# A change to a kernel

A Trainium2 kernel in raw Bass. Each change is traced through the code before it is run; then its result is given, and at the end why.

## The inputs

From the reference program:

~~~python
kernel_name = 'mk_gps_d1_gnn_r16_95bb1b'
~~~

The reference program's inputs, by name, type and shape:

~~~text
x: float32 [3125, 256]
src: int32 [100000]
dst: int32 [100000]
edge_attr_16: float32 [100000, 16]
L0_gnn_W_l: float32 [256, 256]
L0_gnn_b_l: float32 [256]
L0_gnn_W_r: float32 [256, 256]
L0_gnn_b_r: float32 [256]
L0_gnn_W_e: float32 [256, 16]
L0_gnn_att: float32 [4, 64]
L0_gnn_bias: float32 [256]
L0_mix_Wq: float32 [4, 256, 256]
L0_mix_Wk: float32 [4, 256, 256]
L0_mix_Wv: float32 [4, 256, 256]
L0_mix_Wo: float32 [4, 256, 256]
L0_mix_bo: float32 [4, 256]
L0_mix_ln1_g: float32 [4, 256]
L0_mix_ln1_b: float32 [4, 256]
L0_mix_W1: float32 [4, 256, 1024]
L0_mix_b1: float32 [4, 1024]
L0_mix_W2: float32 [4, 1024, 256]
L0_mix_b2: float32 [4, 256]
L0_mix_ln2_g: float32 [4, 256]
L0_mix_ln2_b: float32 [4, 256]
L0_ffn_Wr: float32 [256, 8]
L0_ffn_W1s: float32 [256, 1024]
L0_ffn_b1s: float32 [1024]
L0_ffn_W2s: float32 [1024, 256]
L0_ffn_b2s: float32 [256]
L0_ffn_W1p: float32 [8, 256, 1024]
L0_ffn_b1p: float32 [8, 1024]
L0_ffn_W2p: float32 [8, 1024, 256]
L0_ffn_b2p: float32 [8, 256]
~~~

## The kernel

This version passes the check below. Parts that the changes do not touch are left out, as marked.

~~~python
from contextlib import ExitStack
import numpy as np
import concourse.bass as bass
from concourse import mybir
F32 = mybir.dt.float32
I32 = mybir.dt.int32
U32 = mybir.dt.uint32
ALU = mybir.AluOpType
ACT = mybir.ActivationFunctionType
AX = mybir.AxisListType
N, D = 3125, 256
P = 125
# ... lines 13 to 20 left out
EXPERTS = 8
E, ED = 100000, 16
TE = 128
# ... lines 24 to 31 left out
IG = 4
BSTEPS = 7
BI = IG * BSTEPS
# ... lines 35 to 38 left out
STEPS = NB * BSTEPS
RING = 2 * BSTEPS
ROUNDS = STEPS // RING
CH = -(-IG * STEPS // 128)
ITEMS = 128 * CH
RI = IG * RING
STAGED = RI * (ROUNDS + 2)
ZSLOTS = NT * D // (IG * GD)
EARLY = 4
LTS = BSTEPS
# ... lines 49 to 75 left out
def layer_norm(v, s, tag, n, src, dst, st, mv, ve, rstd):
    v.sem_inc(s[tag + "_seen"], 1)
# ... lines 78 to 81 left out
def norm_scales(v, s, tag, n, st, mv, ve):
    v.wait_ge(s[tag + "_stats"], GT * n + GT)
    v.sem_inc(s[tag + "_seen"], 1)
# ... lines 85 to 110 left out
def row(x, g, j):
    return x[:, g * GT + j, :] if isinstance(g, int) else x[:, bass.ds(g * GT + j, 1), :].rearrange("p a d -> p (a d)")
def picked(a, l):
    if isinstance(l, int):
        return a[l]
    return a[bass.ds(l, 1)].rearrange("a b c -> (a b) c" if len(a.shape) == 3 else "a b -> (a b)")
def mixer(nc, s, XS, KK, ident, w, x, xn_d, sums_d, xx_d, ln1, scale0, HT, wide, kept, next_w, next_wr, next_b1):
    with ExitStack() as c:
# ... lines 119 to 180 left out
        def _(sp):
# ... lines 182 to 196 left out
            sp.sem_inc(s["m_ln1_w"], 32)
# ... lines 198 to 219 left out
        def _(p):
# ... lines 221 to 227 left out
            def group(a, g):
                return a[:, g * GT:(g + 1) * GT, :] if isinstance(g, int) else a[:, bass.ds(g * GT, GT), :]
            def parts_of(g):
                rows = slice(g * GN, (g + 1) * GN) if isinstance(g, int) else bass.ds(g * GN, GN)
# ... lines 232 to 234 left out
            def summed(g, n):
                p.wait_ge(s["m_parts"], 48 * n + 48)
                p.sem_inc(s["m_seen"], 1)
# ... lines 238 to 241 left out
                p.sem_inc(s["m_seen"], 1)
# ... lines 243 to 246 left out
            def next_parts(g):
                p.wait_ge(s["m_xx"], 16 * g)
                p.sem_inc(s["m_seen"], 1)
# ... lines 250 to 283 left out
        def _(pe):
            def cols(g, j):
                return slice((g * GT + j) * P, (g * GT + j + 1) * P) if isinstance(g, int) else bass.ds((g * GT + j) * P, P)
# ... lines 287 to 504 left out
        def _(v):
# ... lines 506 to 519 left out
            def group_cols(g):
                return lambda k: HT[:, k, g * GN:(g + 1) * GN] if isinstance(g, int) else HT[:, k, bass.ds(g * GN, GN)]
# ... lines 522 to 552 left out
            def add_rows(l, g, base, parity, n):
                v.wait_ge(s["m_biased"], 2 * NG * l + n + 1)
                v.sem_inc(s["m_bias_seen"], 1)
                added(l, g, base, parity, range(GT))
            def biased(l, g, which):
                x = XS[:, g * GT:(g + 1) * GT, :] if isinstance(g, int) else XS[:, bass.ds(g * GT, GT), :]
# ... lines 559 to 564 left out
            def added_with_stats(l, g, base, parity, n):
                v.wait_ge(s["m_biased"], 2 * NG * l + n + 1)
                v.sem_inc(s["m_bias_seen"], 1)
                for j in range(GT + 1):
                    if j < GT:
                        added(l, g, base, parity, (j,))
                    if j:
                        v.wait_ge(s["m_o_out"], PER_O * l + base + j + 2)
                        v.sem_inc(s["m_ln_seen"], 1)
# ... lines 574 to 577 left out
            for name, k in (("m_t_out", 1), ("m_o_out", 2), ("m_gelu", 2)):
                v.sem_inc(s[name], k)
            for g in range(2):
                if g:
                    v.wait_ge(s["m_ln_out"], GT)
                    v.sem_inc(s["m_ln_out"], GT)
# ... lines 584 to 588 left out
            v.sem_inc(s["m_ln_out"], 2 * GT)
            v.wait_ge(s["m_first_out"], 2 * GT)
            v.sem_inc(s["m_ln_out"], 2 * GT)
            def ln1_out(l, g, ln=ln1):
                out_transposed(PER_T * l + FILL_LN1[g], group_cols(g), ln)
            def layer(l, last):
                def q_out(g):
                    out_transposed(PER_T * l + FILL_Q[g], group_cols(g))
                def k_less(g):
                    if g == 0:
                        v.wait_ge(s["m_kmax_rows"], l + 1)
                        v.sem_inc(s["m_k_seen"], 1)
# ... lines 601 to 657 left out
                v.sem_inc(s["m_bias_seen"], 1)
# ... lines 659 to 715 left out
def graph_attention(nc, s, zone, XS, ident, x, xn_d, g, sums_d, scratch, ln1, ln1_of, scale0):
    key_d, dl_d, eat_d, ea_d, xl_d, wl_d, tl_d, breaks_d, any_d = (scratch[n] for n in ("key", "dl", "eat", "ea", "xl", "wl", "tl", "breaks", "any"))
    by_head = lambda a: a.rearrange("p (h d) -> p h d", h=GH)
    with ExitStack() as keep:
# ... lines 720 to 722 left out
        SRCX = kept("g_srcx", [TE, ITEMS], I32)
        DLX = kept("g_dlx", [TE, ITEMS])
        WP = kept("g_wp", [1, ITEMS // IG], I32)
# ... lines 726 to 728 left out
        with ExitStack() as c:
# ... lines 730 to 765 left out
            wf = sb("i_wf", [1, ITEMS // IG, 2])
# ... lines 767 to 866 left out
            def _(p):
# ... lines 868 to 887 left out
                for k in range(CH):
                    at = bass.IndirectOffsetOnAxis(ap=tile_i[:, k:k + 1], axis=0)
                    p.indirect_dma_start(out=src_i[:, k, :], out_offset=None, in_=g["src"], in_offset=at).then_inc(s["i_src" if k else "i_src0"], 16)
                    p.indirect_dma_start(out=dst_i[:, k, :], out_offset=None, in_=g["dst"], in_offset=at).then_inc(s["i_dst"], 16)
# ... lines 892 to 894 left out
                    elif k == 1:
                        at = bass.IndirectOffsetOnAxis(ap=tile_i[:, 0:1], axis=0)
                        p.indirect_dma_start(out=eaT[:, :], out_offset=None, in_=g["eaT"], in_offset=at).then_inc(s["i_ea"], 16)
                        p.indirect_dma_start(out=ea[:, :], out_offset=None, in_=g["ea"], in_offset=at).then_inc(s["i_ea"], 16)
# ... lines 899 to 913 left out
                for n in range(IG * EARLY):
                    p.indirect_dma_start(out=zone[:, n * GD:(n + 1) * GD], out_offset=None, in_=xl_d,
                                         in_offset=bass.IndirectOffsetOnAxis(ap=SRCX[:, n:n + 1], axis=0)).then_inc(s["g_early"], 16)
                p.wait_ge(s["g_early"], 16 * IG * EARLY)
# ... lines 918 to 1084 left out
                        v.wait_ge(s["i_inside"], 1)
                        v.scalar_tensor_tensor(out=ok[:, 0, :, :], in0=dl[:, :, :], scalar=0.0, in1=ok[:, 1, :, :], op0=ALU.is_ge, op1=ALU.mult).then_inc(s["i_inside"], 1)
                    elif w == 5:
                        v.wait_ge(s["i_inside"], 2)
                        v.tensor_tensor(ok[:, 0, :, :], ok[:, 0, :, :], dst_f[:, :, :], ALU.mult).then_inc(s["i_key"], 1)
                    elif w == FLAGS:
                        v.wait_ge(s["i_beside"], 32)
                    if 1 <= w - TURNS < CH:
                        rows_turned(w - TURNS)
                    if FLAGS <= w < FLAGS + 2:
                        b = beside[w - FLAGS]
                        v.tensor_tensor(b, b, ok[:, 0, :, :], ALU.not_equal).then_inc(s["i_unlike"], 1)
                    elif FLAGS + 2 <= w < FLAGS + 4:
                        n = w - FLAGS - 2
                        v.wait_ge(s["i_unlike"], n + 1)
                        v.tensor_scalar(beside[n], beside[n], LOW, None, ALU.mult).then_inc(s["i_breaks"], 1)
                    elif FLAGS + 4 <= w < FLAGS + 6:
                        n = w - FLAGS - 4
                        v.wait_ge(s["i_breaks"], n + 1)
                        v.tensor_reduce(anyb[:, n, :], beside[n], AX.X, ALU.min).then_inc(s["i_any"], 1)
                for w in range(NW):
                    v.wait_ge(s["p_lr"], NW + w + 1)
                    v.tensor_tensor(XRW[0:WN, w, :], pP[0:WN, w % 4, 0:GD], blr[:, 1, :], ALU.add).then_inc(s["p_xr"], 1)
                    between(w)
                v.wait_ge(s["i_any_turned"], 1)
                v.tensor_copy(anyT[:, :], pN[0:2 * CH, 0:128]).then_inc(s["i_anyT"], 1)
        with ExitStack() as mid:
            ACC = mid.enter_context(nc.sbuf_tensor("g_acc", [WN, NW, MW], F32))
            with ExitStack() as c:
                def sb(name, shape, dt=F32):
                    return c.enter_context(nc.sbuf_tensor(name, shape, dt))
                ring = sb("a_g", [TE, RING - ZSLOTS, IG, GD])
                LT = sb("a_lt", [128, LTS, IG, TE])
                DB = sb("a_db", [WN, 2, IG, TE])
                IX = sb("a_ix", [TE, 2, BI], I32)
                R = sb("a_r", [TE, IG, GD])
                AX_ = sb("a_alpha", [TE, 2, GH, BP])
                BR = sb("c_breaks", [CP, 2, 2, TE])
                ANY = sb("c_any", [1, 2, 2, GH, BP])
                FB = sb("c_fb", [CP, 2, TE])
                PC = sb("c_pc", [CP, 2, TE])
                ST = sb("c_state", [1, 2, 2, CP + 1])
                IN = sb("c_init", [CP, 2])
                PCX = sb("c_pcx", [TE, 2, BI, GH, 2])
                fade = sb("c_fade", [1, GH])
                one = sb("c_one", [1, 1])
                low = sb("c_low", [1, GH])
                minus = sb("c_minus", [1, GH])
                M = sb("b_m", [TE, 2, IG, MW])
                OH = sb("b_oh", [TE, 2, IG, WN])
                TIX = sb("a_tix", [RI, 1], I32)
                STG = sb("a_stage", [RI, 2, ED * TE])
                node = sb("a_node", [128, 1])
                nodes = sb("b_nodes", [TE, WN])
                pS = c.enter_context(nc.psum_tensor("a_pS", [128, IG, 512], F32))
                pM = c.enter_context(nc.psum_tensor("b_pM", [128, 2, 512], F32))
                pA = c.enter_context(nc.psum_tensor("c_pA", [128, 512], F32))
                pY = c.enter_context(nc.psum_tensor("c_pY", [128, 512], F32))
                block = c.enter_context(nc.Block())
                TILES_AT, GATHER_AT, STORE_AT = 0, 2, 5
                def by_item(row):
                    return row.rearrange("p (h i) -> p h i", h=GH)
                def gathered(k):
                    if k < ZSLOTS:
                        return zone[:, k * IG * GD:(k + 1) * IG * GD].rearrange("p (i d) -> p i d", i=IG)
                    return ring[:, k - ZSLOTS, :, :]
                def rounds(eng, slot):
                    for t in range(RING):
                        slot(0, 0, t)
                    with nc.Fori(1, ROUNDS, engines=[eng.engine], head_slot={eng.engine: 0}) as i:
                        base = eng.snap(RING * i)
                        for t in range(RING):
                            slot(i, base, t)
                def tail(slot):
                    for t in range(ADD):
                        slot(ROUNDS, STEPS, t)
                def wait(eng, name, base, c):
                    if not isinstance(base, int) or base + c > 0:
                        eng.wait_ge(s[name], base + c)
                def exists(base, t, k):
# ... lines 1165 to 1172 stand in the diff
                        return tau, t // BSTEPS == 0, 2 * i if t // BSTEPS == 0 else 2 * i + 1
                    n = 2 * i + t // BSTEPS
                    return (tau, t // BSTEPS == 0, n) if 1 <= n <= NB else (None, None, None)
                def four(base, c):
                    at = IG * (base + c)
                    return slice(at, at + IG) if isinstance(at, int) else bass.ds(at, IG)
                @block.sync
                def _(sp):
                    def sources(i, par, batch):
                        at = batch * BI
                        at = slice(at, at + BI) if isinstance(at, int) else bass.ds(at, BI)
                        sp.dma_start(IX[:, par, :], SRCX[:, at]).then_inc(s[f"a_ix{par}"], 16)
                    def nodes_of(base, c, k):
                        sp.dma_start(DB[:, k, :, :], dl_d[four(base, c), :].rearrange("i e -> (i e)").unsqueeze(0).broadcast_to([WN, IG * TE])
                                     .rearrange("p (i e) -> p i e", i=IG)).then_inc(s[f"a_db{k}"], 16)
                    def attributes_of(base, c, k):
                        sp.dma_start(LT[WN:128, k, :, :], eat_d[four(base, c), :].rearrange("i (c e) -> c i e", c=ED)).then_inc(s[f"a_eat{k}"], 16)
                    def breaks_of(batch, par):
                        at = batch * BI
                        at = slice(at, at + BI) if isinstance(at, int) else bass.ds(at, BI)
                        for h in range(GH):
                            sp.dma_start(BR[h * BP:h * BP + BI, par, :, :], breaks_d[at, :].rearrange("i (n e) -> i n e", n=2)).then_inc(s[f"c_breaks{par}"], 16)
                        for n in range(2):
                            sp.dma_start(ANY[0:1, par, n, :, 1 - n:1 - n + BI],
                                         any_d[n:n + 1, at].unsqueeze(1).broadcast_to([1, GH, BI])).then_inc(s[f"c_breaks{par}"], 16)
                    nodes_of(0, 0, 0)
                    attributes_of(0, 0, 0)
                    sources(0, 0, 0)
                    nodes_of(0, 1, 1)
                    for k in range(1, 4):
                        attributes_of(0, k, k)
                    nodes_ahead, attributes_ahead = 3, 4
                    sp.wait_ge(s["a_const"], 7)
                    def staged(i):
                        at = RI * i + 2 * RI
                        return slice(at, at + RI) if isinstance(at, int) else bass.ds(at, RI)
                    def slot(i, base, t):
                        if exists(base, t, 0) and t == TILES_AT:
                            wait(sp, "s_gathered", 32 * i, 0)
                            sp.dma_start(TIX[:, :], tl_d[staged(i)].unsqueeze(1)).then_inc(s["s_tiles"], 16)
                        elif exists(base, t, 0) and t == STORE_AT:
                            sp.wait_ge(s["s_gathered"], 32 * i + 32)
                            sp.dma_start(eat_d[staged(i), :], STG[:, 0, :]).then_inc(s["s_staged"], 16)
                            sp.dma_start(ea_d[staged(i), :], STG[:, 1, :]).then_inc(s["s_staged"], 16)
                        elif exists(base, t, 0) and t == RING - attributes_ahead:
                            wait(sp, "s_staged", 32 * i, 0)
                        if exists(base, t, 0):
                            if t % BSTEPS == 0:
                                wait(sp, "a_scored1", base, t)
                                sources(i, 1 - t // BSTEPS, 2 * i + t // BSTEPS + 1)
                            wait(sp, "a_onehot", base, t + 1)
                            nodes_of(base, t + 2, t % 2)
                            wait(sp, "a_scored1", base, t - 2)
                            attributes_of(base, t + attributes_ahead, (t + attributes_ahead) % LTS)
                            if t % BSTEPS == 2:
                                breaks_of(2 * i + t // BSTEPS, t // BSTEPS)
                        if exists(base, t, -WEIGH):
                            wait(sp, "b_summed1", base, t - WEIGH - 1)
                            sp.dma_start(M[:, t % 2, :, EA0:EA0 + ED], ea_d[four(base, t - WEIGH), :].rearrange("i (e c) -> e i c", c=ED)).then_inc(s[f"b_ea{t % 2}"], 16)
                    rounds(sp, slot)
                    tail(slot)
                    sp.wait_ge(s["s_staged"], 32 * ROUNDS)
                    for k in range(2):
                        sp.wait_ge(s[f"a_db{k}"], 16 * (STEPS // 2 + 1))
                        sp.wait_ge(s[f"a_ix{k}"], 16 * (NB // 2 + 1 - k))
                    for k in range(LTS):
                        sp.wait_ge(s[f"a_eat{k}"], 16 * (STEPS // LTS + (k < attributes_ahead)))
                @block.gpsimd
                def _(p):
                    p.iota(node[:, :], pattern=[[0, 1]], base=0, channel_multiplier=1, allow_small_or_imprecise_dtypes=True).then_inc(s["a_const"], 1)
                    p.iota(nodes[:, :], pattern=[[1, WN]], base=0, channel_multiplier=0, allow_small_or_imprecise_dtypes=True).then_inc(s["a_const"], 1)
                    def slot(i, base, t):
                        if t == GATHER_AT:
                            p.wait_ge(s["s_tiles"], 16 * i + 16)
                            wait(p, "s_staged", 32 * i, 0)
                            p.sem_inc(s["a_seen"], 1)
                            for n, a in enumerate((g["eaT"], g["ea"])):
                                p.indirect_dma_start(out=STG[:, n, :], out_offset=None, in_=a,
                                                     in_offset=bass.IndirectOffsetOnAxis(ap=TIX[:, 0:1], axis=0)).then_inc(s["s_gathered"], 16)
                        if t % BSTEPS == 0:
                            p.wait_ge(s[f"a_ix{t // BSTEPS}"], 16 * i + 16)
                            p.sem_inc(s["a_seen"], 1)
                        if at_start(i) and t < EARLY:
                            return
                        wait(p, "b_weighed", base, t + 1 - RING)
                        p.sem_inc(s["a_seen"], 1)
                        for j in range(IG):
                            n = IG * (t % BSTEPS) + j
# ... lines 1261 to 1268 stand in the diff
                    def slot(i, base, t):
                        scoring, summing = exists(base, t, 0), exists(base, t, -SUM)
                        tau, odd, n = chain_of(i, t)
                        par = 1 if odd else 0
                        lt = LT[:, t % LTS, :, :]
                        def window_rows(h, ws):
                            return XRW[:, bass.ds(ws[h], 1), :].rearrange("p a d -> p (a d)")
                        def scores_of_first(ws):
                            wait(pe, "a_gated0", base, t)
                            for j in (0, 1):
                                o = pS[0:TE, j, 0:GD]
                                pe.matmul(o, lt[:, j, :], window_rows(0, ws), start=True, stop=False)
                                ins = pe.matmul(o, ident[:, :], gathered(t)[:, j, :], start=False, stop=True)
                            ins.then_inc(s["a_scored0"], 1)
                        def scores_of_second(ws):
                            wait(pe, "a_filled", base, t + 1)
                            for j in (2, 3):
                                ins = pe.matmul(pS[0:TE, j, 0:GD], lt[:, j, :], window_rows(1, ws), start=False, stop=True, skip_group_check=True)
                            ins.then_inc(s["a_scored1"], 1)
                        def sums(h):
                            b = (t - SUM) % 2
                            wait(pe, f"b_added{h}", base, t - SUM)
                            for j in (2 * h, 2 * h + 1):
                                ins = pe.matmul(pM[0:WN, h, 0:MW], OH[:, b, j, :], M[:, b, j, :], start=(j == 2 * h), stop=(j == 2 * h + 1))
                            ins.then_inc(s[f"b_summed{h}"], 1)
                        if scoring:
                            both = pe.value_load(WP[0:1, (slice(base + t, base + t + 1) if isinstance(base, int) else bass.ds(base + t, 1))],
                                                 min_val=0, max_val=1023)
                            ws = [pe.snap(both & 31).with_bounds(min_val=0, max_val=NW - 1), pe.snap(both >> 5).with_bounds(min_val=0, max_val=NW - 1)]
# ... lines 1298 to 1304 stand in the diff
                            pe.transpose(pA[0:CP, 0:TE], AX_[:, par, :, :].rearrange("p h i -> p (h i)"), ident[:, :]).then_inc(s["c_turned"], 1)
                        elif tau == 3:
                            pe.wait_ge(s["c_p"], n)
                            pe.wait_ge(s["c_cl"], n)
                            for d in range(2):
                                ins = pe.transpose(pY[0:TE, 256 + d * CP:256 + (d + 1) * CP], PC[:, d, :], ident[0:CP, 0:CP])
                            ins.then_inc(s["c_back"], 1)
                        if scoring:
                            scores_of_second(ws)
                        if tau == 1:
                            pe.wait_ge(s["c_rowscan"], n)
                            for d in range(2):
                                ins = pe.matmul(pY[0:CP, 240 + d:241 + d], ST[0:1, par, d, d:d + CP], one[:, :], start=True, stop=True)
                            ins.then_inc(s["c_cols"], 1)
                        if summing:
                            ts = (t - SUM) % RING
                            wait(pe, "b_weighed", base, t - SUM + 1)
                            if i is ROUNDS and t - 1 < WEIGH:
                                pe.wait_ge(s["b_shared"], t)
                            wait(pe, "b_onehot", base, t - SUM + 1)
                            pe.wait_ge(s[f"b_ea{(t - SUM) % 2}"], 112 * (i if t >= SUM else i - 1) + 16 * (ts // 2) + 16)
                            sums(0)
                        if tau == 0:
                            pe.wait_ge(s["c_scan"], n)
                            wait(pe, "c_pcx", n, -1)
                            rows = [by_item(pY[0:1, d * CP:(d + 1) * CP]) for d in range(2)]
                            eye = by_item(ident[0:CP, 0:CP])[:, :, 0:BI]
                            pe.matmul(rows[0][:, :, 1:], FB[:, 0, TE - 1:TE], eye, start=True, stop=True)
                            pe.matmul(rows[0][:, :, 0], one[:, :], by_item(ST[0:1, 1 - par, 0, 0:CP])[:, :, BI], start=True, stop=True)
                            pe.matmul(rows[1][:, :, BI], one[:, :], low[:, :], start=True, stop=True)
                            pe.matmul(rows[1][:, :, 0:BI], FB[:, 1, 0:1], eye, start=True, stop=True).then_inc(s["c_rows"], 1)
                        if summing:
                            sums(1)
                        if tau == 2:
                            pe.wait_ge(s["c_diff"], n)
                            pe.matmul(pA[0:1, 0:GH], FB[:, 0, 0:1], by_item(ident[0:CP, 0:CP])[:, :, 0], start=True, stop=True).then_inc(s["c_new"], 1)
                        elif tau == 4:
                            pe.wait_ge(s["c_fade"], n)
                            row = OH[0:1, (t - SUM) % 2, 0, :]
                            pe.matmul(pA[0:WN, 0:GH], row, fade[:, :], start=True, stop=False)
                            pe.matmul(pA[0:WN, 0:GH], row, minus[:, :], start=False, stop=True).then_inc(s["c_scale"], 1)
                    for j in (2, 3):
                        ins = pe.matmul(pS[0:TE, j, 0:GD], ident[:, :], XRW[:, 0, :], start=True, stop=True)
                    ins.then_inc(s["a_opened"], 1)
                    pe.wait_ge(s["a_const"], 7)
                    rounds(pe, slot)
                    tail(slot)
                @block.scalar
                def _(a):
                    def slot(i, base, t):
                        tau, odd, n = chain_of(i, t)
# ... lines 1356 to 1362 stand in the diff
                            a.wait_ge(s["c_back"], n)
                            a.activation(PCX[:, par, :, :, :].rearrange("p i h d -> p d h i"),
                                         pY[0:TE, 256:256 + 2 * CP].rearrange("p (d h i) -> p d h i", d=2, h=GH)[:, :, :, 0:BI], ACT.Copy).then_inc(s["c_pcx"], 1)
                            a.wait_ge(s["c_pcx"], n)
                        elif tau == 4:
                            a.wait_ge(s["c_less"], n)
                            a.activation(fade[:, :], fade[:, :], ACT.Exp).then_inc(s["c_fade"], 1)
                        if exists(base, t, -WEIGH):
                            ts = (t - WEIGH) % RING
                            of, m = PCX[:, ts // BSTEPS, :, :, :], M[:, t % 2, :, :]
                            first = IG * (ts % BSTEPS)
                            wait(a, "b_summed1", base, t - WEIGH - 1)
                            a.activation(m[:, :, 0:GD].rearrange("p i (h d) -> p i h d", h=GH)[:, :, :, HD:GW], of[:, first:first + IG, :, :], ACT.Copy)
                            for j in range(IG if exists(base, t, 0) else IG // 2):
                                for h in range(GH):
                                    part = slice(h * GW, h * GW + HD)
                                    ins = a.activation(m[:, j, part], gathered(ts)[:, j, part], ACT.Copy, scale=of[:, first + j, h, 0:1])
                            ins.then_inc(s["b_weighed"], 1)
                        if tau == 2:
                            a.wait_ge(s["c_diff"], n)
                            a.activation(PC[:, 0, :], FB[:, 1, :], ACT.Exp).then_inc(s["c_p"], 1)
                    a.wait_ge(s["a_opened"], 1)
                    rounds(a, slot)
                    tail(slot)
                @block.vector
                def _(v):
                    v.memset(M[:, :, :, MW - 1:MW], 1.0).then_inc(s["a_const"], 1)
                    v.memset(ST[:, :, :, :], LOW)
                    v.memset(AX_[:, :, :, :], 0.0)
                    v.memset(BR[:, :, :, :], 0.0)
                    v.memset(ANY[:, :, :, :, :], LOW).then_inc(s["a_const"], 1)
                    v.memset(one[:, :], 1.0).then_inc(s["a_const"], 1)
                    v.memset(low[:, :], LOW).then_inc(s["a_const"], 1)
                    v.memset(minus[:, :], -1.0).then_inc(s["a_const"], 1)
                    v.wait_ge(s["a_const"], 7)
                    flat = ACC[:, :, :].rearrange("p w m -> p (w m)")
                    CLEARED = (2, 3, 4, 5, 6, 9, 10)
                    CLEAR_W = NW // len(CLEARED)
                    def onehot(i, t):
                        k = t % 2
                        v.wait_ge(s[f"a_db{k}"], 112 * i + 16 * (t // 2) + 16)
                        v.tensor_scalar(LT[0:WN, t % LTS, :, :], DB[:, k, :, :], node[0:WN, 0:1], None, ALU.is_equal).then_inc(s["a_onehot"], 1)
                    def slot(i, base, t):
                        scoring, adding, weighing = exists(base, t, 0), exists(base, t, -ADD), exists(base, t, -WEIGH)
                        tau, odd, n = chain_of(i, t)
                        par = 1 if odd else 0
                        scores = pA[0:CP, 0:TE]
                        def gate(h):
                            wait(v, f"a_scored{h}", base, t + 1)
                            v.scalar_tensor_tensor(out=R[:, 2 * h:2 * h + 2, :], in0=pS[0:TE, 2 * h:2 * h + 2, 0:GD], scalar=0.0,
                                                   in1=attx[:, :].unsqueeze(1).broadcast_to([TE, 2, GD]), op0=ALU.max, op1=ALU.mult).then_inc(s[f"a_gated{h}"], 1)
                        def add(h, at):
                            wait(v, f"b_summed{h}", base, t - ADD + 1)
                            wait(v, f"b_added{1 - h}", base, t - ADD + h)
                            w = flat[:, bass.ds(at[h].with_bounds(min_val=0, max_val=(NW - 1) * MW), MW)]
                            v.tensor_tensor(w, w, pM[0:WN, h, 0:MW], ALU.add).then_inc(s[f"b_added{h}"], 1)
                        if adding:
                            q = base + (t - ADD)
                            both = v.value_load(WP[0:1, (slice(q, q + 1) if isinstance(q, int) else bass.ds(q, 1))], min_val=0, max_val=1023)
                            at = [v.snap((both & 31) * MW), v.snap((both >> 5) * MW)]
                        if tau == 5:
                            v.wait_ge(s["c_scale"], n)
                            wait(v, "b_added1", base, t - ADD)
                            w = flat[:, bass.ds(at[0].with_bounds(min_val=0, max_val=(NW - 1) * MW), GD)].rearrange("p (h d) -> p h d", h=GH)[:, :, 0:HD + 1]
                            v.scalar_tensor_tensor(out=w, in0=pA[0:WN, 0:GH].unsqueeze(2).broadcast_to([WN, GH, HD + 1]), scalar=1.0,
                                                   in1=w, op0=ALU.add, op1=ALU.mult).then_inc(s["c_faded"], 1)
                            if not scoring:
                                v.wait_ge(s["c_faded"], n)
                        if at_start(i) and t in CLEARED:
                            at_w = CLEAR_W * CLEARED.index(t)
                            v.memset(ACC[:, at_w:at_w + CLEAR_W, :], 0.0).then_inc(s["b_zeroed"], 1)
                        elif at_start(i) and t == ADD:
                            v.wait_ge(s["b_zeroed"], len(CLEARED))
                        if scoring and tau == 5:
                            onehot(i + (t + 1) // RING, (t + 1) % RING)
                            v.wait_ge(s["c_faded"], n)
                        if adding:
                            add(0, at)
                        if scoring and tau != 5:
                            onehot(i + (t + 1) // RING, (t + 1) % RING)
# ... lines 1443 to 1460 left out
                        if weighing and not scoring:
                            ts = (t - WEIGH) % RING
                            first = IG * (ts % BSTEPS) + 2
                            v.wait_ge(s["c_pcx"], (STEPS + t - WEIGH) // BSTEPS + 1)
                            wait(v, "b_summed1", base, t - WEIGH - 1)
                            heads_of = lambda r: r.rearrange("p i (h d) -> p i h d", h=GH)[:, :, :, 0:HD]
                            v.tensor_tensor(heads_of(M[:, t % 2, 2:4, 0:GD]), heads_of(gathered(ts)[:, 2:4, :]),
                                            PCX[:, ts // BSTEPS, first:first + 2, :, 0:1].broadcast_to([TE, 2, GH, HD]), ALU.mult).then_inc(s["b_shared"], 1)
                        if weighing:
                            wait(v, "b_summed1", base, t - WEIGH - 1)
                            v.tensor_tensor(OH[:, t % 2, :, :], nodes[:, :].unsqueeze(1).broadcast_to([TE, IG, WN]),
                                            DLX[:, four(base, t - WEIGH)].unsqueeze(2).broadcast_to([TE, IG, WN]), ALU.is_equal).then_inc(s["b_onehot"], 1)
                        if tau == 1:
# ... lines 1474 to 1476 left out
                            v.sem_inc(s["c_seen"], 1)
# ... lines 1478 to 1485 left out
                        if scoring:
                            wait(v, "a_gated1", base, t + 1)
                            i0 = IG * (t % BSTEPS)
                            v.tensor_reduce(AX_[:, t // BSTEPS, :, i0:i0 + IG].rearrange("p h i -> p i h"), R[:, :, :].rearrange("p i (h d) -> p i h d", h=GH),
# ... lines 1490 to 1674 left out
def experts(nc, s, XS, NR, ident, w, out, nr_d, y_d, HT, wide, kept, wr, b1):
    with ExitStack() as c:
# ... lines 1677 to 1722 left out
        before = room[:, :].rearrange("p (b e) -> p b e", e=EXPERTS)
# ... lines 1724 to 1747 left out
        def landed(b, h):
            if not isinstance(b, int):
                return 16 * b + (32 if h == 0 else 16)
            return 16 * sum(len(tiles_in(a)) for a in range(h, b + 1, 2))
# ... lines 1752 to 1769 left out
        def _(sp):
# ... lines 1771 to 1773 left out
            def free(G):
                sp.wait_ge(s["f_gelu"], FC * G - FC + 4)
                sp.sem_inc(s["f_seen"], 1)
            def load_b2(b, h):
                e = sp.value_load(table[0:1, 0, (slice(b, b + 1) if isinstance(b, int) else bass.ds(b, 1))], min_val=0, max_val=EXPERTS - 1)
                sp.wait_ge(s["f_drained"], 2 * (FIRST + b))
                sp.sem_inc(s["f_seen"], 1)
# ... lines 1781 to 1786 left out
            def load_w1(b, h):
                e = sp.value_load(table[0:1, 0, (slice(b, b + 1) if isinstance(b, int) else bass.ds(b, 1))], min_val=0, max_val=EXPERTS - 1)
# ... lines 1789 to 1800 left out
            for h in range(2):
                sp.wait_ge(s[f"f_y{h}"], landed(BLOCKS - 2 + h, h))
# ... lines 1803 to 1819 left out
        def _(p):
# ... lines 1821 to 1842 left out
            def fetch(b, h):
                p.wait_ge(s["f_xgt"], b + 1)
                for r, c in enumerate(tiles_in(b)):
                    p.indirect_dma_start(out=XG[:, h, r, :], out_offset=None, in_=rows_of,
                                         in_offset=bass.IndirectOffsetOnAxis(ap=get[:, c:c + 1], axis=0)).then_inc(s[f"f_xg{h}"], 16)
            def store(b, h):
                for r, c in enumerate(tiles_in(b)):
                    p.wait_ge(s["f_drained"], 2 * (FIRST + b) + (4 if single(b) else 3 + r))
                    p.indirect_dma_start(out=y_d, out_offset=bass.IndirectOffsetOnAxis(ap=put[:, c:c + 1], axis=0),
                                         in_=Y[:, h, r, :], in_offset=None).then_inc(s[f"f_y{h}"], 16)
# ... lines 1853 to 1858 left out
            for h in range(2):
                p.wait_ge(s[f"f_y{h}"], landed(BLOCKS - 2 + h, h))
        @block.tensor
        def _(pe):
# ... lines 1863 to 1909 left out
            def rows_block(b, h):
                e8 = pe.value_load(table[0:1, 1, (slice(b, b + 1) if isinstance(b, int) else bass.ds(b, 1))],
                                   min_val=0, max_val=(EXPERTS - 1) * FC)
                rows(FIRST + b, h, 1 if single(b) else 2, 128, lambda f: w2[:, bass.ds(e8 + f, 1), :].rearrange("p a d -> p (a d)"),
                     2 if single(b) else 1)
            def turn(b, h):
                pe.wait_ge(s["f_xgt"], b + 1)
                pe.wait_ge(s[f"f_xg{h}"], landed(b, h))
# ... lines 1918 to 1987 left out
        def _(v):
# ... lines 1989 to 1993 left out
            v.sem_inc(s["f_gelu"], 4)
            v.sem_inc(s["f_drained"], 2)
            v.sem_inc(s["f_xgt"], 2)
# ... lines 1997 to 2067 left out
            then(v.tensor_tensor(before[:, :, :], nbi[:, :].unsqueeze(1).broadcast_to([P, BLOCKS, EXPERTS]),
                                 bnum[:, :].unsqueeze(2).broadcast_to([P, BLOCKS, EXPERTS]), ALU.is_le))
            v.tensor_scalar(left[:, :], jnum[:, :], spill[:, 0:1], None, ALU.subtract)
            then(v.tensor_reduce(eb[:, 0, :], before[:, :, :], AX.X, ALU.add))
# ... lines 2072 to 2119 left out
            def block_rows(b, h):
                if not isinstance(b, int) or b >= 2:
                    v.wait_ge(s[f"f_y{h}"], landed(b - 2, h))
# ... lines 2123 to 2240 left out
~~~

## The check

Each version is built for the chip and then run in the instruction-level simulator with its race detector on. The run must end, and the outputs must be finite and agree with the reference within bounds. A version can fail by a data race, a semaphore race, a deadlock, NaN or inf, wrong values, a read of memory that it has not written, or a refusal by the build. The simulator fills memory that was never written with NaN and refuses most reads of bytes that still belong to an earlier tile. The race detector takes semaphore waits and drains, with what follows from them, as order. Queue order serves between TensorE's matmuls and transposes, except in the row-tile case below; on another engine it does not order a compute instruction's write after an earlier compute instruction's read, whatever the distance. It also counts as data races, when nothing orders them, two engines on one PSUM bank and 32-partition quadrant, reads included; two matmuls from different row tiles of one tiling mode into one bank and quadrant; and two Pool instructions in which different Q7 cores both read or both write the same 16 partitions, the cores being counted from each operand's start partition. A wait on an engine's compute instruction covers its earlier compute instructions. Most reads of SBUF or PSUM bytes last written under another tensor's name are refused, padding included.

## Change 1, to the kernel above

~~~diff
--- before.py
+++ after.py
@@ -1165,8 +1165,8 @@
                     return not isinstance(base, int) or 0 <= base + t + k < STEPS
                 def at_start(i):
                     return isinstance(i, int) and i == 0
-                def rows_landed(i, t):
-                    return 64 * i if t < EARLY else 64 * i + 64
+                def landed(i, t):
+                    return 16 * RING * i + 16 * (t + 1 - EARLY)
                 def chain_of(i, t):
                     tau = t % BSTEPS
                     if not isinstance(i, int):
@@ -1261,8 +1261,11 @@
                             if j % 2 == 0:
                                 wait(p, f"a_scored{j // 2}", base, t + 1 - AHEAD)
                                 p.sem_inc(s["a_seen"], 1)
+                            if not (at_start(i) and t == EARLY and j < 2):
+                                p.wait_ge(s[f"a_h{(j + 2) % IG}"], landed(i, t - (1 if j < 2 else 0)))
+                                p.sem_inc(s["a_seen"], 1)
                             p.indirect_dma_start(out=gathered(t)[:, j, :], out_offset=None, in_=xl_d,
-                                                 in_offset=bass.IndirectOffsetOnAxis(ap=IX[:, t // BSTEPS, n:n + 1], axis=0)).then_inc(s[f"a_g{t}"], 16)
+                                                 in_offset=bass.IndirectOffsetOnAxis(ap=IX[:, t // BSTEPS, n:n + 1], axis=0)).then_inc(s[f"a_h{j}"], 16)
                     rounds(p, slot)
                 @block.tensor
                 def _(pe):
@@ -1298,7 +1301,8 @@
                             wait(pe, "a_onehot", base, t + 1)
                             pe.wait_ge(s[f"a_eat{t % LTS}"], 32 * i + 16 * (t // LTS) + 16)
                             if not (at_start(i) and t < EARLY):
-                                pe.wait_ge(s[f"a_g{t}"], rows_landed(i, t))
+                                for j in (0, 1):
+                                    pe.wait_ge(s[f"a_h{j}"], landed(i, t))
                             scores_of_first(ws)
                         if tau == 0:
                             wait(pe, "a_alpha", base, t)
@@ -1356,7 +1360,8 @@
                         par = 1 if odd else 0
                         if exists(base, t, 0):
                             if not (at_start(i) and t < EARLY):
-                                a.wait_ge(s[f"a_g{t}"], rows_landed(i, t))
+                                for j in (2, 3):
+                                    a.wait_ge(s[f"a_h{j}"], landed(i, t))
                             wait(a, "a_gated1", base, t)
                             a.activation(pS[0:TE, 2:4, 0:GD], gathered(t)[:, 2:4, :], ACT.Copy).then_inc(s["a_filled"], 1)
                         if tau == 3:
~~~

### Trace

1. Hunks in order.
   - Hunk 1: `rows_landed(i, t)` (64 per round and ring slot) becomes `landed(i, t) = 16 * RING * i + 16 * (t + 1 - EARLY)`.
   - Hunk 2: on Pool, each gather of lane j now increments `a_h{j}` instead of `a_g{t}`. A wait on `a_h{(j + 2) % IG}` and an `a_seen` increment come first, except at i=0, t=4, j<2.
   - Hunk 3: PE waits on `a_h0` and `a_h1` instead of `a_g{t}`.
   - Hunk 4: ScalarE waits on `a_h2` and `a_h3` instead of `a_g{t}`.
   - Buffers: `zone` and `ring` through `gathered(t)`. No tile, bank or shape changes.

2. Counts of `landed`, with RING = 14 and EARLY = 4. Each `a_h{j}` receives one DMA of 16 per step, from i=0, t=4 on, because Pool returns for t<4 in round 0.
   - At (0,4): 16 * 1 = 16, the first DMA.
   - At (0,13): 160, the tenth.
   - At (1,0): 224 + 16 * (-3) = 176, the eleventh.
   - At (1,3): 224, the fourteenth. At (1,4): 240.
   - At (2,0): 448 - 48 = 400. Round 1 ends at 224 + 160 = 384, so 400 is the next one.
   - The last round ends at 224 * (ROUNDS - 1) + 160, which is 16 * (STEPS - 4), exactly the DMAs issued. The formula agrees on every trip.

3. Does Pool wait for the right value, and only for DMAs already issued? The argument is `landed(i, t - (1 if j < 2 else 0))`.
   - t=4, round 0: j=0 and j=1 do not wait. j=2 waits `a_h0` >= 16, issued two gathers before. j=3 waits `a_h1` >= 16.
   - t=5: j=0 waits `a_h2` >= 16 and j=1 waits `a_h3` >= 16, both from t=4. j=2 waits `a_h0` >= 32, issued at j=0 of t=5.
   - (1,0), j=0: landed(1,-1) = 224 - 64 = 160 on `a_h2`, the last gather of round 0.
   - In every case the awaited DMA stands earlier on the same queue and needs nothing later. No cycle arises from these waits. The older waits, `b_weighed` and `a_scored{j // 2}` at `t + 1 - AHEAD`, keep their values.

4. Can two DMAs in flight share one `a_h{j}`? The Trainium skill's DMA page warns that with two in flight on one semaphore, a wait can pass before the earlier has fully landed.
   - `a_h0` at t+1 is issued after j=2 of step t, which waited `a_h0` >= landed(t).
   - `a_h1` at t+1 follows j=3 of step t, which waited `a_h1` >= landed(t).
   - `a_h2` at t+1 follows j=0 of step t+1, which waited `a_h2` >= landed(t).
   - `a_h3` at t+1 follows j=1 of step t+1, which waited `a_h3` >= landed(t).
   - The exempt case, t=4 with j<2, issues the first DMA of `a_h0` and `a_h1`, so nothing precedes it.
   - Each semaphore has at most one DMA in flight. A value 16*m is met only by the m-th DMA's full completion. The wait with its `p.sem_inc(s["a_seen"], 1)` stands before the next issue on Pool. The suspicion of a semaphore race closes on these four chains.

5. PE's reads. `scores_of_first` reads `gathered(t)[:, j, :]` for j in (0, 1), and PE waits `a_h0` and `a_h1` at landed(i, t). Those are exactly the two lanes read. `scores_of_second` uses no gathered rows; lanes 2 and 3 enter through ScalarE's fill and `a_filled`. For i=0, t<4 the rows come from `g_early`, waited in the earlier block. Closed.

6. ScalarE's reads. The fill reads `gathered(t)[:, 2:4, :]`, covered by `a_h2` and `a_h3`. The weighing later reads all of `gathered(ts)[:, j, part]`, lanes 0 and 1 included, and ScalarE no longer waits on those lanes directly. Is the read of lanes 0 and 1 ordered after their gathers?
   - Through Pool: lane 2's gather at t was issued after Pool's wait `a_h0` >= landed(i, t), and lane 3's after `a_h1` >= landed(i, t). ScalarE saw both complete at slot t, before the weighing at t + WEIGH.
   - A second path: PE waited for lanes 0 and 1, then came `a_scored0`, then `a_scored1`, which follows it on PE, and the Vector gate with `a_gated1`. ScalarE waits `a_gated1` >= base + t at later scoring slots.
   - In the tail no new fill occurs, but the steps weighed were filled earlier by the same engine, so the Pool path still holds. Closed by the lane pairing in hunk 2.

7. Vector's reads. `b_shared` in the tail reads `gathered(ts)[:, 2:4, :]` after waiting on `c_pcx`, which ScalarE raises in the tail after the last fill. ScalarE had waited `a_h2` and `a_h3` before that fill. Closed.

8. Overwrites of a ring slot. The gather for (i, t) overwrites step base + t - RING.
   - `wait(p, "b_weighed", base, t + 1 - RING)` covers ScalarE's reads. The `b_weighed` increment is on its last activation, which covers earlier ones, the fill included.
   - PE's read of lanes 0 and 1 is complete before that: the gate of that step preceded the alpha chain to `PCX` which the weighing reads, and Pool also waits `a_scored0`.
   - Write after write against the previous gather: Pool itself has waited for every lane of earlier steps (step 4), and 14 steps lie between. Closed.

9. Last trip and the end of the block. At (ROUNDS - 1, 13) PE waits `a_h0` and `a_h1`, ScalarE `a_h2` and `a_h3`, each at 16 * (STEPS - 4). No gather is left unobserved. In `tail`, `exists(base, t, 0)` is false, so `landed` is never asked for a step beyond the end.

10. Legality and names. `landed` is local to this scope; the one in `experts` belongs to another function. Both printed uses of `rows_landed` are replaced. In the loop, `224 * i` plus a negative constant has the shape of expressions already passed to `wait_ge` (`base + c` with negative c, `112 * i + ...`). Its smallest value in the loop is 160. No printed line waits on `a_seen`, so the added increments shift no count.

11. Where `s["a_h0"]` to `s["a_h3"]` come into being is in left-out lines. Four names replace fourteen, so the number of semaphores does not grow. That lookup stays unchecked.

12. Weighing: counts, single flight per semaphore and all consumer orders hold, and no wait points forward. The riskiest new access is ScalarE's weighing read of lanes 0 and 1 without a direct wait. It is closed by `p.wait_ge(s[f"a_h{(j + 2) % IG}"], landed(i, t - (1 if j < 2 else 0)))`, which puts lane 0 before lane 2 and lane 1 before lane 3. The remaining doubt is the unseen creation of the semaphores. The forecast is that the version passes.

Verdict before the run: it passes the check (chance of passing: 88 in 100).

### Result

The version passed the check. It also gave the right result on a Trainium2 chip.

## Why change 1 passed

A near version failed with a semaphore race:

~~~text
SemaphoreRace: Pool (I-1544) waits for semaphore $186 a_g4 >= 16, which can be met by Pool (I-1537) (incremented it to 16) and also by Pool (I-1540) (incremented it to 32): on hardware the wait may pass after either.
~~~

From that version to this one:

~~~diff
--- before.py
+++ after.py
@@ -1166,6 +1166,6 @@
                 def at_start(i):
                     return isinstance(i, int) and i == 0
-                def rows_landed(i, t):
-                    return 64 * i if t < EARLY else 64 * i + 64
+                def landed(i, t):
+                    return 16 * RING * i + 16 * (t + 1 - EARLY)
                 def chain_of(i, t):
                     tau = t % BSTEPS
@@ -1242,14 +1242,4 @@
                     p.iota(node[:, :], pattern=[[0, 1]], base=0, channel_multiplier=1, allow_small_or_imprecise_dtypes=True).then_inc(s["a_const"], 1)
                     p.iota(nodes[:, :], pattern=[[1, WN]], base=0, channel_multiplier=0, allow_small_or_imprecise_dtypes=True).then_inc(s["a_const"], 1)
-                    def two_back_landed(i, t, j):
-                        if j >= 2:
-                            step, before, k = t, rows_landed(i, t) - 64, j - 2
-                        else:
-                            if at_start(i) and t <= EARLY:
-                                return
-                            step, k = (t - 1) % RING, j + 2
-                            before = rows_landed(i if t else i - 1, step) - 64
-                        p.wait_ge(s[f"a_g{step}"], before + 16 * (k + 1))
-                        p.sem_inc(s["a_seen"], 1)
                     def slot(i, base, t):
                         if t == GATHER_AT:
@@ -1272,7 +1262,9 @@
                                 wait(p, f"a_scored{j // 2}", base, t + 1 - AHEAD)
                                 p.sem_inc(s["a_seen"], 1)
-                            two_back_landed(i, t, j)
+                            if not (at_start(i) and t == EARLY and j < 2):
+                                p.wait_ge(s[f"a_h{(j + 2) % IG}"], landed(i, t - (1 if j < 2 else 0)))
+                                p.sem_inc(s["a_seen"], 1)
                             p.indirect_dma_start(out=gathered(t)[:, j, :], out_offset=None, in_=xl_d,
-                                                 in_offset=bass.IndirectOffsetOnAxis(ap=IX[:, t // BSTEPS, n:n + 1], axis=0)).then_inc(s[f"a_g{t}"], 16)
+                                                 in_offset=bass.IndirectOffsetOnAxis(ap=IX[:, t // BSTEPS, n:n + 1], axis=0)).then_inc(s[f"a_h{j}"], 16)
                     rounds(p, slot)
                 @block.tensor
@@ -1310,5 +1302,6 @@
                             pe.wait_ge(s[f"a_eat{t % LTS}"], 32 * i + 16 * (t // LTS) + 16)
                             if not (at_start(i) and t < EARLY):
-                                pe.wait_ge(s[f"a_g{t}"], rows_landed(i, t))
+                                for j in (0, 1):
+                                    pe.wait_ge(s[f"a_h{j}"], landed(i, t))
                             scores_of_first(ws)
                         if tau == 0:
@@ -1368,5 +1361,6 @@
                         if exists(base, t, 0):
                             if not (at_start(i) and t < EARLY):
-                                a.wait_ge(s[f"a_g{t}"], rows_landed(i, t))
+                                for j in (2, 3):
+                                    a.wait_ge(s[f"a_h{j}"], landed(i, t))
                             wait(a, "a_gated1", base, t)
                             a.activation(pS[0:TE, 2:4, 0:GD], gathered(t)[:, 2:4, :], ACT.Copy).then_inc(s["a_filled"], 1)
~~~

The change could most easily have broken in how completions are counted while two gathers are in flight. Each `a_h{j}` takes one gather per step. Before lane j is issued again, Pool has waited on its previous value: lane 0 inside lane 2's turn of the same step, lane 2 inside lane 0's turn of the next, and lanes 1 and 3 likewise. The line is `p.wait_ge(s[f"a_h{(j + 2) % IG}"], landed(i, t - (1 if j < 2 else 0)))`. One gather at most is in flight per semaphore, so value 16m has one meaning.

The near version had the same two-back rhythm, but all four lanes of a step incremented `a_g{t}`. At round 0, t = 4, its wait for lane 2 was `a_g4` >= 0 + 16 * 1 = 16, with lanes 0 and 1 both issued. The message names that wait: `a_g4 >= 16` can be met by I-1537 or by I-1540, likely lanes 0 and 1. The message states the rule. The Trainium skill's DMA page gives its ground: SDMA engines finish independently, so DMAs sharing a semaphore can fill each other's count, and it advises one semaphore per in-flight slot.

Readers follow the split: PE waits for lanes 0 and 1, ScalarE for 2 and 3, and ScalarE's later read of lanes 0 and 1 is covered because lanes 2 and 3 were issued only after those landed.

The trace in hindsight. The forecast was right. Step 4 decided it: four chains leave one DMA in flight per `a_h{j}`, which is what the near version lacked. Step 2's values recount correctly: 16, 160, 176, 224, 240, 400, and 16 * (STEPS - 4) at the end. Step 6 closes the riskiest read through the lane pairing.

Step 8 is false in "Pool itself has waited for every lane of earlier steps (step 4), and 14 steps lie between" only if taken as all earlier steps: before lane 0 of step t, Pool has not yet waited for lane 3 of t - 1. For the slot's previous gather, 14 steps back, it holds.

Step 7 is false in part where it says that ScalarE raises `c_pcx` in the tail after the last fill. `PCX` of the first batch is written at slot 10 of round 0, so `WEIGH` is at least 10, and the first tail slots ask only for NB - 1, which ScalarE raises at slot 10 of the last round, before its last fill. The order still holds, because the steps weighed in those slots were filled before that.

Step 11 rested on left-out lines. The result settles that the four semaphores exist, and the chip run gave the right result.

To carry over. When several DMAs in flight share a semaphore and a wait asks for fewer than all of them, check which completions can meet that value; with one semaphore per lane, check that each lane's earlier DMA is waited for before the next is issued.
